# A change to a kernel

A Trainium2 kernel in raw Bass. Each change is traced through the code before it is run; then its result is given, and at the end why.

## The inputs

From the reference program:

~~~python
kernel_name = 'mk_seq_postln_d1_jaxref_r8_f9eae1'
_drawn_inputs = setup_inputs
def setup_inputs(seed: int=0):
    np.random.seed(seed)
    _w = jnp.asarray
    def _L0_attn_setup():
        import jax, jax.numpy as jnp
        import numpy as np
        import math
        B, S, HID = (2, 500, 128)
        H, W, STRIDE = (16, 64, 32)
        D = HID // H
        key = jax.random.key(seed)
        ks = jax.random.split(key, 10)
        std = 0.02
        inp = {'hidden_states': jax.random.normal(ks[0], (B, S, HID), dtype=jnp.float32), 'Wq': jax.random.normal(ks[1], (HID, HID), dtype=jnp.float32) * std, 'bq': jnp.zeros((HID,), dtype=jnp.float32), 'Wk': jax.random.normal(ks[2], (HID, HID), dtype=jnp.float32) * std, 'bk': jnp.zeros((HID,), dtype=jnp.float32), 'Wv': jax.random.normal(ks[3], (HID, HID), dtype=jnp.float32) * std, 'bv': jnp.zeros((HID,), dtype=jnp.float32), 'Wo': jax.random.normal(ks[4], (HID, HID), dtype=jnp.float32) * std, 'bo': jnp.zeros((HID,), dtype=jnp.float32), 'pos_bias': jax.random.normal(ks[5], (H, W, W), dtype=jnp.float32) * std}
        return inp
    _L0_attn_in = _L0_attn_setup()
    def _L0_ffn_setup():
        import jax, jax.numpy as jnp
        import numpy as np
        TOP_K = 2
        key = jax.random.key(seed)
        k0, k1, k2, k3, k4 = jax.random.split(key, 5)
        B, S, D, H, E = (4, 256, 128, 256, 8)
        x = jax.random.normal(k0, (B, S, D), dtype=jnp.float32)
        router_w = jax.random.normal(k1, (E, D), dtype=jnp.float32) * D ** (-0.5)
        w_gate = jax.random.normal(k2, (E, D, H), dtype=jnp.float32) * D ** (-0.5)
        w_up = jax.random.normal(k3, (E, D, H), dtype=jnp.float32) * D ** (-0.5)
        w_down = jax.random.normal(k4, (E, H, D), dtype=jnp.float32) * H ** (-0.5)
        return {'x': x, 'router_w': router_w, 'w_gate': w_gate, 'w_up': w_up, 'w_down': w_down}
    _L0_ffn_in = _L0_ffn_setup()
    _d = {'L0_attn_hidden_states': _L0_attn_in['hidden_states'], 'L0_attn_Wq': _L0_attn_in['Wq'], 'L0_attn_bq': _L0_attn_in['bq'], 'L0_attn_Wk': _L0_attn_in['Wk'], 'L0_attn_bk': _L0_attn_in['bk'], 'L0_attn_Wv': _L0_attn_in['Wv'], 'L0_attn_bv': _L0_attn_in['bv'], 'L0_attn_Wo': _L0_attn_in['Wo'], 'L0_attn_bo': _L0_attn_in['bo'], 'L0_attn_pos_bias': _L0_attn_in['pos_bias'], 'L0_ffn_router_w': _L0_ffn_in['router_w'], 'L0_ffn_w_gate': _L0_ffn_in['w_gate'], 'L0_ffn_w_up': _L0_ffn_in['w_up'], 'L0_ffn_w_down': _L0_ffn_in['w_down']}
    _x0 = _d['L0_attn_hidden_states']
    _d['L0_attn_hidden_states'] = jax.random.normal(jax.random.fold_in(jax.random.key(seed), 1), (32, 256, 128), dtype=_x0.dtype)
    del _x0
    return _d
def setup_inputs(seed=0):
    import zlib
    import numpy as np
    out = dict(_drawn_inputs(seed))
    spreads = {'L0_attn_bq': (0.0, 0.8),
     'L0_attn_bk': (0.0, 2.0),
     'L0_attn_bv': (0.0, 0.1),
     'L0_attn_bo': (0.0, 0.1)}
    factors = {'L0_attn_Wq': 7.716, 'L0_attn_Wk': 7.525, 'L0_attn_pos_bias': 26.638}
    for name, (base, spread) in spreads.items():
        noise = np.random.default_rng([zlib.crc32(name.encode()), seed]).standard_normal(out[name].shape)
        drawn = base * np.exp(spread * noise) if base else spread * noise
        out[name] = jnp.asarray(drawn.astype(out[name].dtype))
    for name, factor in factors.items():
        out[name] = (out[name] * factor).astype(out[name].dtype)
    return out
~~~

## The kernel

This version passes the check below. Parts that the changes do not touch are left out, as marked.

~~~python
from contextlib import ExitStack
import concourse.bass as bass
from concourse import mybir
F32 = mybir.dt.float32
F32R = mybir.dt.float32r
F16 = mybir.dt.float16
BF16 = mybir.dt.bfloat16
U32 = mybir.dt.uint32
I32 = mybir.dt.int32
ALU = mybir.AluOpType
ACT = mybir.ActivationFunctionType
AX_X = mybir.AxisListType.X
P = 128
B, S, DM = 32, 256, 128
H, W, STRIDE = 16, 64, 32
D = DM // H
E, HID = 8, 256
EPS = 1e-5
EULER = 2.718281828459045
SCALE = 1.0 / float(D) ** 0.5
STEPS = B // 2
TOK = 2 * S
TT = TOK // P
CHUNKS = B * S // TOK
N_TOK = B * S
TOP = 2
ROW = DM + 2
REGION = N_TOK + TOK
FULL = TOP * N_TOK // TOK
SPARE = E - 1
SLOT_CHUNKS = FULL + SPARE
AHEAD = 4
G = 4
C = 4
UNITS = [(0, 64), (128, 192), (256, 320), (384, 448), (32, 96), (288, 352), (160, 416)]
NU = len(UNITS)
SHARES = [(1.0, 0.5), (0.5, 0.5), (0.5, 1.0 / 3.0), (2.0 / 3.0, 1.0)]
TURNS = NU + 2
def share(first_token):
    w = (first_token % S) // STRIDE
    return 0 if w == 0 else 3 if w == 6 else 2 if w == 5 else 1
def place(j, g):
    return 4 * g + j
def build(nc, x, wq, bq, wk, bk, wv, bv, wo, bo, bias, bias_t, rw_t, wg, wu, wd, out):
    x1_dram = nc.dram_tensor("x1_dram", (B * S, DM), F32, kind="Internal").ap()
    scratch = nc.dram_tensor("scratch", (2, 2, 4, C, D * G, TOK), F16, kind="Internal").ap()
    slots = nc.dram_tensor("slots", (E * REGION + SPARE * TOK, ROW), F32, kind="Internal").ap()
    results = nc.dram_tensor("results", (TOP * N_TOK + (E + SPARE) * TOK, DM), F32, kind="Internal").ap()
    results_steps = results[0:TOP * N_TOK, :].rearrange("(i t p c) d -> i p t c d", t=TT, p=P, c=TOP)
    x_steps = x.rearrange("b s d -> (b s) d").rearrange("(i t p) d -> i p t d", t=TT, p=P)
    x1_steps = x1_dram.rearrange("(i t p) d -> i p t d", t=TT, p=P)
    out_steps = out.rearrange("b s d -> (b s) d").rearrange("(i t p) d -> i p t d", t=TT, p=P)
    with ExitStack() as ctx:
        def sb(name, shape, dt=F32):
            return ctx.enter_context(nc.sbuf_tensor(name, shape, dt))
        def sem(name):
            return ctx.enter_context(nc.semaphore(name))
        bank = [ctx.enter_context(nc.psum_tensor(f"bank{i}", [P, 512], F32)) for i in range(2)]
        score_ps = ctx.enter_context(nc.psum_tensor("score_ps", [P, 2, 512], F32))
        scoret_ps = ctx.enter_context(nc.psum_tensor("scoret_ps", [P, 2, 512], F32))
        o_ps = ctx.enter_context(nc.psum_tensor("o_ps", [P, 512], F32))
        ctx_ps = ctx.enter_context(nc.psum_tensor("ctx_ps", [P, 512], F32))
        ident = sb("ident", [P, P])
# ... lines 64 to 67 left out
        minus_half = sb("minus_half", [P, TT])
# ... lines 69 to 78 left out
        rows_sb = sb("rows_sb", [P, TOP, TT, ROW])
# ... lines 80 to 82 left out
        def sb(name, shape, dt=F32):
            return attention.enter_context(nc.sbuf_tensor(name, shape, dt))
# ... lines 85 to 104 left out
        x1_sb = sb("x1_sb", [P, 2, TT, P])
# ... lines 106 to 113 left out
        gate2 = sb("gate2", [P, TT, TOP])
        gsum, ginv = sb("gsum", [P, TT]), sb("ginv", [P, TT])
# ... lines 116 to 120 left out
        x1t_ps, x1t_ready, rows_made = sem("x1t_ps"), sem("x1t_ready"), sem("rows_made")
# ... lines 122 to 145 left out
        recip_done, norm_done = sem("recip_done"), sem("norm_done")
        ctx_done, ctxt_ready, wo_ps = sem("ctx_done"), sem("ctxt_ready"), sem("wo_ps")
        res_done, stats_done, mv_done = sem("res_done"), sem("stats_done"), sem("mv_done")
        ve_done, rstd_done, x1_done, x1_out = sem("ve_done"), sem("rstd_done"), sem("x1_done"), sem("x1_out")
        w_in, rw_in = sem("w_in"), sem("rw_in")
        w_high, w_low = sem("w_high"), sem("w_low")
        load_in, xt2_ps = [sem("load_in0"), sem("load_in1")], sem("xt2_ps")
        x_high, x_low, meta_taken = sem("x_high"), sem("x_low"), sem("meta_taken")
        tables, table_at, filled, made_tables = sem("tables"), sem("table_at"), sem("filled"), sem("made_tables")
        fill_made, tables_begun = sem("fill_made"), sem("tables_begun")
        gate_ps, up_ps, silu_done, h_done = sem("gate_ps"), sem("up_ps"), sem("silu_done"), sem("h_done")
        y_ps, scaled, result_out = sem("y_ps"), sem("scaled"), [sem("result_out0"), sem("result_out1")]
        final_in = [sem(f"final_in{n}") for n in range(AHEAD)]
        sum_done, acc_done = sem("sum_done"), sem("acc_done")
        stats2_done, mv2_done, ve2_done, rstd2_done, y_done, y_out = (
            sem(n) for n in ("stats2_done", "mv2_done", "ve2_done", "rstd2_done", "y_done", "y_out"))
        N_CONST = 8
        LINKS = 15
        def after(eng, semaphore, count):
            if not isinstance(count, int) or count > 0:
                eng.wait_ge(semaphore, count)
        def settle(eng):
            eng.nop(nofuse=True)
        def there(k):
            return not isinstance(k, int) or k < STEPS
        def all_steps(eng, step):
            for i in range(STEPS):
                step(i, i % 2, i == 0, i == STEPS - 1)
        def scatter(k):
            nc.gpsimd.wait_ge(chain, LINKS * (k + 1))
            settle(nc.gpsimd)
            nc.gpsimd.wait_ge(rows_made, k + 1)
            settle(nc.gpsimd)
            for c in range(TOP):
                for q in range(TT):
                    n = TT * c + q
                    nc.gpsimd.indirect_dma_start(slots, bass.IndirectOffsetOnAxis(ap=slot_at[:, n:n + 1], axis=0),
                                                 rows_sb[:, c, q, :], None).then_inc(scattered, 16)
        with nc.Block() as block:
            @block.sync
            def _(sp):
# ... lines 187 to 191 left out
                def load(k, par):
                    after(sp, xt_ps, k)
                    settle(sp)
                    after(sp, xb_ready, k - 1)
                    settle(sp)
                    sp.dma_start(x_sb[:, par, :, :], x_steps[k]).then_inc(x_in, 16)
# ... lines 198 to 226 left out
                def stacks_s(k, par):
                    after(sp, s_ready, NU * (k - 1))
                    settle(sp)
                    stacks(k, par, 0, s_stacked)
                def stacks_t(k, par):
                    after(sp, st_ready, NU * (k - 1))
                    settle(sp)
                    stacks(k, par, 1, t_stacked)
                def weights():
                    sp.dma_start(wgu_sb[:, :, 0:HID], wg.rearrange("e d h -> d e h")).then_inc(w_in, 16)
                    sp.dma_start(wgu_sb[:, :, HID:2 * HID], wu.rearrange("e d h -> d e h")).then_inc(w_in, 16)
                    sp.dma_start(wd_sb[:, :, :, :], wd.rearrange("e (n p) d -> p e n d", p=P)).then_inc(w_in, 16)
# ... lines 239 to 242 left out
                    settle(sp)
                    for a in range(2):
                        sp.dma_start(max_rows[a:a + 1, :, :], maxt_sb[:, 64 * a:64 * a + 64]).then_inc(rows_in, 16)
                def store(k, par):
                    sp.wait_ge(x1_done, k + 1)
                    settle(sp)
                    sp.dma_start(x1_steps[k], x1_sb[:, par, :, :]).then_inc(x1_out, 16)
                def step(i, par, first, last):
                    if there(i + 1):
                        stacks_t(i + 1, 1 - par)
                    if there(i + 3):
                        load(i + 3, 1 - par)
                    if not first:
                        store(i - 1, 1 - par)
                    if there(i + 2):
                        halves_out(i + 2, par)
                        stacks_s(i + 2, par)
                    if there(i + 1):
                        rows(i + 1)
# ... lines 262 to 272 left out
                for n in range(SPARE):
                    at = E * REGION + n * TOK
                    sp.dma_start(slots[at:at + TOK, :].rearrange("(t p) c -> p t c", p=P), fill[:, n, :, :]).then_inc(filled, 16)
                all_steps(sp, step)
                store(STEPS - 1, 1)
                sp.wait_ge(x1_out, 16 * STEPS)
            @block.gpsimd
            def _(pool):
                count = [0]
                def link(ins):
                    count[0] += 1
                    ins.then_inc(made, 1)
                    pool.wait_ge(made, count[0])
# ... lines 286 to 305 left out
                def split(k):
                    after(pool, scratched, 16 * 2 * C * k)
                    for n in range(2):
# ... lines 309 to 311 left out
                        pool.wait_ge(halves, 4 * k + 2 * n + 1)
                        pool.tensor_tensor(qk_hl[:, n, 1, :], qk_f[:, n, :], qk_hl[:, n, 0, :], ALU.subtract).then_inc(halves, 1)
                def norm(k, par):
                    pool.wait_ge(mv_done, k + 1)
                    settle(pool)
                    pool.tensor_scalar(ve[:, :], mean_var[:, :, 1], EPS, None, ALU.add).then_inc(ve_done, 1)
                    pool.wait_ge(ve_done, k + 1)
                    pool.tensor_tensor(rstd[:, :], ve[:, :], minus_half[:, :], ALU.pow).then_inc(rstd_done, 1)
                    pool.wait_ge(rstd_done, k + 1)
                    after(pool, x1_out, 16 * k)
                    settle(pool)
                    for t in range(TT):
                        last = pool.tensor_scalar(x1_sb[:, par, t, :], res[:, t, :], mean_var[:, t, 0:1], rstd[:, t:t + 1],
                                                  ALU.subtract, ALU.mult)
                    last.then_inc(x1_done, 1)
                def powers(k):
                    pool.wait_ge(neg_done, k + 1)
                    settle(pool)
                    pool.tensor_tensor(expo[:, :], euler[:, :], neg_top[:, :], ALU.pow).then_inc(expo_done, 1)
                def step(i, par, first, last):
                    if not first:
                        norm(i - 1, 1 - par)
                    if there(i + 1):
                        add_bias(i + 1, 1 - par)
                    if there(i + 2):
                        split(i + 2)
                    if not first:
                        powers(i - 1)
                        scatter(i - 1)
# ... lines 341 to 440 left out
            def _(dve):
# ... lines 442 to 481 left out
                def link(ins, k, n):
                    ins.then_inc(chain, 1)
                    dve.wait_ge(chain, LINKS * k + n)
                    settle(dve)
# ... lines 486 to 503 left out
                def gates(k):
# ... lines 505 to 510 left out
                    link(dve.reciprocal(ginv[:, :], gsum[:, :]), k, 10)
                    after(dve, scattered, 16 * TOP * TT * k)
                    settle(dve)
                    last = dve.tensor_tensor(rows_sb[:, :, :, DM], gate2[:, :, :].rearrange("p t c -> p c t"),
                                             ginv[:, :].unsqueeze(1).to_broadcast([P, TOP, TT]), ALU.mult)
                    if not (isinstance(k, int) and k == 0):
                        last = dve.tensor_scalar(rows_sb[:, :, :, DM + 1], rows_sb[:, :, :, DM + 1], float(TOP * TOK), None,
                                                 ALU.add)
# ... lines 519 to 760 left out
        def sb(name, shape, dt=F32):
            return ctx.enter_context(nc.sbuf_tensor(name, shape, dt))
# ... lines 763 to 776 left out
        expert_f, first_f, used, unused, spare_at, at_f = (sb(n, [P, SLOT_CHUNKS]) for n in
                                                            ("expert_f", "first_f", "used", "unused", "spare_at", "at_f"))
        expert_at, first_at = sb("expert_at", [P, SLOT_CHUNKS], I32), sb("first_at", [P, SLOT_CHUNKS], I32)
        xin = sb("xin", [P, 2, TT, ROW])
        x_hi, x_lo = sb("x_hi", [P, 2, TOK], F32R), sb("x_lo", [P, 2, TOK], F32R)
        meta = sb("meta", [P, 2, TT, 2])
        silu_sb = sb("silu_sb", [P, 2, TOK])
        h_sb = sb("h_sb", [P, 2, 2, TOK])
        scaled_sb = sb("scaled_sb", [P, 2, TT, DM])
        result_at = [sb(f"result_at{n}", [P, TT], U32) for n in range(2)]
        with nc.Block() as block:
            def table_value(eng, table, s, largest):
                at = table[0:1, s:s + 1] if isinstance(s, int) else table[0:1, bass.ds(s, 1)]
                return eng.value_load(at, min_val=0, max_val=largest)
            def all_chunks(eng, chunk):
                chunk(0, 0, 0)
                chunk(1, 1, 0)
                pairs = (SLOT_CHUNKS - 3) // 2
                with eng.Fori(1, pairs) as t:
                    chunk(2 * t, 0, t)
                    chunk(2 * t + 1, 1, t)
                for s in range(2 * pairs, SLOT_CHUNKS):
                    chunk(s, s % 2, s // 2)
            @block.sync
            def _(sp):
                sp.wait_ge(fill_made, 3)
                for e in range(0, E, 2):
                    at = sp.value_load(fill_at[0:1, e:e + 1], min_val=REGION * e, max_val=REGION * e + N_TOK)
                    sp.dma_start(slots[bass.ds(at, TOK), :].rearrange("(t p) c -> p t c", p=P),
                                 fill[:, e, :, :]).then_inc(filled, 16)
                sp.wait_ge(filled, 16 * (SPARE + E))
                sp.wait_ge(scattered, 16 * TOP * TT * STEPS)
                sp.wait_ge(tables, 1)
                def load(s, par):
                    after(sp, xt2_ps, s - 1)
                    settle(sp)
                    after(sp, meta_taken, s - 1)
                    settle(sp)
                    at = table_value(sp, first_at, s, E * REGION + (SPARE - 1) * TOK)
                    sp.dma_start(xin[:, par, :, :],
                                 slots[bass.ds(at, TOK), :].rearrange("(t p) c -> p t c", p=P)).then_inc(load_in[par], 16)
                def chunk(s, par, pair):
                    load(s, par)
                all_chunks(sp, chunk)
            @block.gpsimd
            def _(pool):
                pool.iota(region[:, :], pattern=[[REGION, E]], base=0, channel_multiplier=0,
                          allow_small_or_imprecise_dtypes=True).then_inc(table_at, 1)
                pool.iota(marks[:, :, :], pattern=[[0, E], [TOK, CHUNKS]], base=0, channel_multiplier=0,
                          allow_small_or_imprecise_dtypes=True).then_inc(table_at, 1)
                pool.iota(upto[:, :, :], pattern=[[1, E], [-1, E]], base=0, channel_multiplier=0,
                          allow_small_or_imprecise_dtypes=True).then_inc(table_at, 1)
                pool.iota(number[:, :, :], pattern=[[1, SLOT_CHUNKS], [0, E]], base=0, channel_multiplier=0,
                          allow_small_or_imprecise_dtypes=True).then_inc(table_at, 1)
                scatter(STEPS - 1)
                def chunk(s, par, pair):
                    pool.wait_ge(scaled, s + 1)
                    settle(pool)
                    for t in range(TT):
                        pool.indirect_dma_start(results, bass.IndirectOffsetOnAxis(ap=result_at[par][:, t:t + 1], axis=0),
                                                scaled_sb[:, par, t, :], None).then_inc(result_out[par], 16)
                all_chunks(pool, chunk)
                for par in range(2):
                    pool.wait_ge(result_out[par], 16 * TT * ((SLOT_CHUNKS + 1 - par) // 2))
            @block.scalar
            def _(act):
                def high(s, par):
                    act.wait_ge(xt2_ps, s + 1)
                    after(act, up_ps, 2 * (s - 1))
                    settle(act)
                    act.copy(x_hi[:, par, :], bank[par][:, :]).then_inc(x_high, 1)
                def weights_high(s, par):
                    e = table_value(act, expert_at, s, E - 1)
                    after(act, up_ps, 2 * (s - 1))
                    settle(act)
                    act.copy(wgu_hi[:, par, :], wgu_sb[:, e, :]).then_inc(w_high, 1)
                def silu(s, hh):
                    act.wait_ge(gate_ps, 2 * s + hh + 1)
                    after(act, h_done, 2 * s + hh - 1)
                    act.activation(silu_sb[:, hh, :], (score_ps, scoret_ps)[hh][:, 0, :], ACT.Silu).then_inc(silu_done, 1)
                def chunk(s, par, pair):
                    silu(s, 0)
                    if not (isinstance(s, int) and s == SLOT_CHUNKS - 1):
                        weights_high(s + 1, 1 - par)
                        high(s + 1, 1 - par)
                    silu(s, 1)
                for e in range(1, E, 2):
                    at = act.value_load(fill_at[0:1, e:e + 1], min_val=REGION * e, max_val=REGION * e + N_TOK)
                    act.dma_start(slots[bass.ds(at, TOK), :].rearrange("(t p) c -> p t c", p=P),
                                  fill[:, e, :, :]).then_inc(filled, 16)
                act.wait_ge(w_in, 48)
                act.wait_ge(tables, 1)
                weights_high(0, 0)
                high(0, 0)
                all_chunks(act, chunk)
            @block.vector
            def _(dve):
                done = [0]
                def link(ins):
                    done[0] += 1
                    ins.then_inc(made_tables, 1)
                    dve.wait_ge(made_tables, done[0])
# ... lines 879 to 908 left out
                def weights_low(s, par):
                    e = table_value(dve, expert_at, s, E - 1)
                    dve.wait_ge(w_high, s + 1)
                    after(dve, up_ps, 2 * (s - 1))
                    settle(dve)
                    dve.tensor_tensor(wgu_lo[:, par, :], wgu_sb[:, e, :], wgu_hi[:, par, :].bitcast(F32),
                                      ALU.subtract).then_inc(w_low, 1)
                def low(s, par):
                    dve.wait_ge(x_high, s + 1)
                    after(dve, up_ps, 2 * (s - 1))
                    settle(dve)
                    dve.tensor_tensor(x_lo[:, par, :], bank[par][:, :], x_hi[:, par, :].bitcast(F32),
                                      ALU.subtract).then_inc(x_low, 1)
                def hidden(s, b, hh):
                    dve.wait_ge(silu_done, 2 * s + hh + 1)
                    dve.wait_ge(up_ps, 2 * s + hh + 1)
                    after(dve, y_ps, s - 1)
                    dve.tensor_tensor(h_sb[:, b, hh, :], silu_sb[:, hh, :], (score_ps, scoret_ps)[hh][:, 1, :],
                                      ALU.mult).then_inc(h_done, 1)
                def scale(s, par, pair):
                    dve.wait_ge(y_ps, s + 1)
                    after(dve, result_out[par], 16 * TT * pair)
                    settle(dve)
                    y = (o_ps, ctx_ps)[par]
                    dve.wait_ge(meta_taken, s + 1)
                    settle(dve)
                    dve.tensor_copy(result_at[par][:, :], meta[:, par, :, 1])
                    for t in range(TT):
                        last = dve.tensor_scalar(scaled_sb[:, par, t, :], y[:, t * P:(t + 1) * P],
                                                 meta[:, par, t, 0:1], None, ALU.mult)
                    last.then_inc(scaled, 1)
                def chunk(s, par, pair):
                    after(dve, scaled, s - 1)
                    settle(dve)
                    dve.tensor_copy(meta[:, par, :, :], xin[:, par, :, DM:ROW]).then_inc(meta_taken, 1)
                    hidden(s, par, 0)
                    if not (isinstance(s, int) and s == SLOT_CHUNKS - 1):
                        weights_low(s + 1, 1 - par)
                        low(s + 1, 1 - par)
                    hidden(s, par, 1)
                    if not (isinstance(s, int) and s == 0):
                        scale(s - 1, 1 - par, pair - 1 + par)
                weights_low(0, 0)
                low(0, 0)
                all_chunks(dve, chunk)
                scale(SLOT_CHUNKS - 1, (SLOT_CHUNKS - 1) % 2, (SLOT_CHUNKS - 1) // 2)
            @block.tensor
            def _(pe):
                pe.wait_ge(w_in, 48)
                pe.wait_ge(tables, 1)
                def turn(s, par, t):
                    pe.wait_ge(load_in[par], 16 * (t + 1))
                    after(pe, x_low, s - 1)
                    for q in range(TT):
                        last = pe.transpose(bank[par][:, q * P:(q + 1) * P], xin[:, par, q, 0:DM], ident[:, :])
                    last.then_inc(xt2_ps, 1)
                def gate_up(s, par, hh):
                    after(pe, h_done, 2 * s + hh - 1)
                    if hh == 0:
                        pe.wait_ge(x_low, s + 1)
                        pe.wait_ge(w_low, s + 1)
                    for n, signal in ((0, gate_ps), (1, up_ps)):
                        cols = slice(n * HID + hh * P, n * HID + hh * P + P)
                        out_ps = (score_ps, scoret_ps)[hh][:, n, :]
                        pe.matmul(out_ps, wgu_hi[:, par, cols], x_lo[:, par, :], start=True, stop=False)
                        pe.matmul(out_ps, wgu_lo[:, par, cols], x_hi[:, par, :], start=False, stop=False)
                        pe.matmul(out_ps, wgu_hi[:, par, cols], x_hi[:, par, :], start=False, stop=True).then_inc(signal, 1)
                def down(s, par):
                    e = table_value(pe, expert_at, s, E - 1)
                    pe.wait_ge(h_done, 2 * s + 2)
                    after(pe, scaled, s - 1)
                    y = (o_ps, ctx_ps)[par]
                    for t in range(TT):
                        cols = slice(t * P, (t + 1) * P)
                        for c in range(2):
                            last = pe.matmul(y[:, cols], h_sb[:, par, c, cols], wd_sb[:, e, c, :],
                                             start=(c == 0), stop=(c == 1))
                    last.then_inc(y_ps, 1)
                def chunk(s, par, pair):
                    gate_up(s, par, 0)
                    if not (isinstance(s, int) and s == SLOT_CHUNKS - 1):
                        turn(s + 1, 1 - par, pair + par)
                    gate_up(s, par, 1)
                    if not (isinstance(s, int) and s == 0):
                        down(s - 1, 1 - par)
                turn(0, 0, 0)
                all_chunks(pe, chunk)
                down(SLOT_CHUNKS - 1, (SLOT_CHUNKS - 1) % 2)
        final_x = sb("final_x", [P, AHEAD, TT, DM])
        final_y = sb("final_y", [P, AHEAD, TT, TOP, DM])
        total_sb = sb("total_sb", [P, AHEAD, TT, DM])
        stats2, mv2 = sb("stats2", [P, TT, 6]), sb("mv2", [P, 2, TT, 2])
        ve2, rstd2 = sb("ve2", [P, TT]), sb("rstd2", [P, 2, TT])
        y_sb = sb("y_sb", [P, 2, TT, DM])
        with nc.Block() as block:
            @block.sync
            def _(sp):
                def load(k, par):
                    after(sp, acc_done, k + 1 - AHEAD)
                    sp.dma_start(final_x[:, par, :, :], x1_steps[k]).then_inc(final_in[par], 16)
                    sp.dma_start(final_y[:, par, :, :, :], results_steps[k]).then_inc(final_in[par], 16)
                for k in range(CHUNKS):
                    load(k, k % AHEAD)
            @block.gpsimd
            def _(pool):
                def choices(k, buf):
                    pool.wait_ge(final_in[buf], 32 * (k // AHEAD + 1))
                    after(pool, y_done, k + 1 - AHEAD)
                    pool.tensor_tensor(total_sb[:, buf, :, :], final_y[:, buf, :, 0, :], final_y[:, buf, :, 1, :],
                                       ALU.add).then_inc(sum_done, 1)
                choices(0, 0)
                for k in range(CHUNKS):
                    if k + 1 < CHUNKS:
                        choices(k + 1, (k + 1) % AHEAD)
                    after(pool, rstd2_done, k)
                    pool.wait_ge(mv2_done, k + 1)
                    pool.tensor_scalar(ve2[:, :], mv2[:, k % 2, :, 1], EPS, None, ALU.add).then_inc(ve2_done, 1)
                    pool.wait_ge(ve2_done, k + 1)
                    after(pool, y_done, k - 1)
                    pool.tensor_tensor(rstd2[:, k % 2, :], ve2[:, :], minus_half[:, :], ALU.pow).then_inc(rstd2_done, 1)
            @block.scalar
            def _(act):
                for k in range(CHUNKS):
                    act.wait_ge(y_done, k + 1)
                    after(act, y_out, 16 * k)
                    act.dma_start(out_steps[k], y_sb[:, k % 2, :, :]).then_inc(y_out, 16)
                act.wait_ge(y_out, 16 * CHUNKS)
            @block.vector
            def _(dve):
                def normalise_out(k, par):
                    buf = k % AHEAD
                    dve.wait_ge(rstd2_done, k + 1)
                    after(dve, y_out, 16 * (k - 1))
                    for t in range(TT):
                        last = dve.tensor_scalar(y_sb[:, par, t, :], total_sb[:, buf, t, :], mv2[:, par, t, 0:1],
                                                 rstd2[:, par, t:t + 1], ALU.subtract, ALU.mult)
                    last.then_inc(y_done, 1)
                for k in range(CHUNKS):
                    par, buf = k % 2, k % AHEAD
                    dve.wait_ge(sum_done, k + 1)
                    dve.tensor_tensor(total_sb[:, buf, :, :], total_sb[:, buf, :, :], final_x[:, buf, :, :],
                                      ALU.add).then_inc(acc_done, 1)
                    dve.wait_ge(acc_done, k + 1)
                    for t in range(TT):
                        last = dve.bn_stats(stats2[:, t, :], total_sb[:, buf, t, :])
                    last.then_inc(stats2_done, 1)
                    dve.wait_ge(stats2_done, k + 1)
                    after(dve, y_done, k - 1)
                    for t in range(TT):
                        last = dve.bn_aggr(mv2[:, par, t, :], stats2[:, t, :])
                    last.then_inc(mv2_done, 1)
                    if k:
                        normalise_out(k - 1, 1 - par)
                normalise_out(CHUNKS - 1, (CHUNKS - 1) % 2)
def kernel(**inputs):
    import numpy as np
    import concourse.bacc as bacc
# ... lines 1066 to 1075 left out
    bias = a["pos_bias"][order]
# ... lines 1077 to 1084 left out
    for name, v in arrays.items():
        v = np.ascontiguousarray(v)
        feeds[f"in_{name}"] = v
        args.append(nc.dram_tensor(f"in_{name}", v.shape, mb.dt.from_np(v.dtype), kind="ExternalInput").ap())
    args.append(nc.dram_tensor("out_0", (B, S, DM), mb.dt.float32, kind="ExternalOutput").ap())
# ... lines 1090 to 1093 left out
~~~

## The check

Each version is built for the chip and then run in the instruction-level simulator with its race detector on. The run must end, and the outputs must be finite and agree with the reference within bounds. A version can fail by a data race, a semaphore race, a deadlock, NaN or inf, wrong values, a read of memory that it has not written, or a refusal by the build. The simulator fills memory that was never written with NaN and refuses most reads of bytes that still belong to an earlier tile. The race detector takes semaphore waits and drains, with what follows from them, as order. Queue order serves between TensorE's matmuls and transposes, except in the row-tile case below; on another engine it does not order a compute instruction's write after an earlier compute instruction's read, whatever the distance. It also counts as data races, when nothing orders them, two engines on one PSUM bank and 32-partition quadrant, reads included; two matmuls from different row tiles of one tiling mode into one bank and quadrant; and two Pool instructions in which different Q7 cores both read or both write the same 16 partitions, the cores being counted from each operand's start partition. A wait on an engine's compute instruction covers its earlier compute instructions. Most reads of SBUF or PSUM bytes last written under another tensor's name are refused, padding included.

## Change 1, to the kernel above

~~~diff
--- before.py
+++ after.py
@@ -29,7 +29,8 @@
 FULL = TOP * N_TOK // TOK
 SPARE = E - 1
 SLOT_CHUNKS = FULL + SPARE
-AHEAD = 4
+AHEAD = 8
+XBUF = 4
 G = 4
 C = 4
 UNITS = [(0, 64), (128, 192), (256, 320), (384, 448), (32, 96), (288, 352), (160, 416)]
@@ -42,14 +43,12 @@
 def place(j, g):
     return 4 * g + j
 def build(nc, x, wq, bq, wk, bk, wv, bv, wo, bo, bias, bias_t, rw_t, wg, wu, wd, out):
-    x1_dram = nc.dram_tensor("x1_dram", (B * S, DM), F32, kind="Internal").ap()
     scratch = nc.dram_tensor("scratch", (2, 2, 4, C, D * G, TOK), F16, kind="Internal").ap()
     slots = nc.dram_tensor("slots", (E * REGION + SPARE * TOK, ROW), F32, kind="Internal").ap()
     results = nc.dram_tensor("results", (TOP * N_TOK + (E + SPARE) * TOK, DM), F32, kind="Internal").ap()
-    results_steps = results[0:TOP * N_TOK, :].rearrange("(i t p c) d -> i p t c d", t=TT, p=P, c=TOP)
+    results_steps = results[0:TOP * N_TOK, :].rearrange("(i p t c) d -> i p (t c d)", t=TT, p=P, c=TOP)
     x_steps = x.rearrange("b s d -> (b s) d").rearrange("(i t p) d -> i p t d", t=TT, p=P)
-    x1_steps = x1_dram.rearrange("(i t p) d -> i p t d", t=TT, p=P)
-    out_steps = out.rearrange("b s d -> (b s) d").rearrange("(i t p) d -> i p t d", t=TT, p=P)
+    out_steps = out.rearrange("b s d -> (b s) d").rearrange("(i p t) d -> i p (t d)", t=TT, p=P)
     with ExitStack() as ctx:
         def sb(name, shape, dt=F32):
             return ctx.enter_context(nc.sbuf_tensor(name, shape, dt))
@@ -146,17 +145,17 @@
         recip_done, norm_done = sem("recip_done"), sem("norm_done")
         ctx_done, ctxt_ready, wo_ps = sem("ctx_done"), sem("ctxt_ready"), sem("wo_ps")
         res_done, stats_done, mv_done = sem("res_done"), sem("stats_done"), sem("mv_done")
-        ve_done, rstd_done, x1_done, x1_out = sem("ve_done"), sem("rstd_done"), sem("x1_done"), sem("x1_out")
+        ve_done, rstd_done, x1_done = sem("ve_done"), sem("rstd_done"), sem("x1_done")
         w_in, rw_in = sem("w_in"), sem("rw_in")
         w_high, w_low = sem("w_high"), sem("w_low")
-        load_in, xt2_ps = [sem("load_in0"), sem("load_in1")], sem("xt2_ps")
+        load_in, xt2_ps = [sem(f"load_in{n}") for n in range(XBUF)], sem("xt2_ps")
         x_high, x_low, meta_taken = sem("x_high"), sem("x_low"), sem("meta_taken")
         tables, table_at, filled, made_tables = sem("tables"), sem("table_at"), sem("filled"), sem("made_tables")
         fill_made, tables_begun = sem("fill_made"), sem("tables_begun")
         gate_ps, up_ps, silu_done, h_done = sem("gate_ps"), sem("up_ps"), sem("silu_done"), sem("h_done")
         y_ps, scaled, result_out = sem("y_ps"), sem("scaled"), [sem("result_out0"), sem("result_out1")]
         final_in = [sem(f"final_in{n}") for n in range(AHEAD)]
-        sum_done, acc_done = sem("sum_done"), sem("acc_done")
+        sum_done, shift2_done = sem("sum_done"), sem("shift2_done")
         stats2_done, mv2_done, ve2_done, rstd2_done, y_done, y_out = (
             sem(n) for n in ("stats2_done", "mv2_done", "ve2_done", "rstd2_done", "y_done", "y_out"))
         N_CONST = 8
@@ -243,17 +242,11 @@
                     settle(sp)
                     for a in range(2):
                         sp.dma_start(max_rows[a:a + 1, :, :], maxt_sb[:, 64 * a:64 * a + 64]).then_inc(rows_in, 16)
-                def store(k, par):
-                    sp.wait_ge(x1_done, k + 1)
-                    settle(sp)
-                    sp.dma_start(x1_steps[k], x1_sb[:, par, :, :]).then_inc(x1_out, 16)
                 def step(i, par, first, last):
                     if there(i + 1):
                         stacks_t(i + 1, 1 - par)
                     if there(i + 3):
                         load(i + 3, 1 - par)
-                    if not first:
-                        store(i - 1, 1 - par)
                     if there(i + 2):
                         halves_out(i + 2, par)
                         stacks_s(i + 2, par)
@@ -274,8 +267,6 @@
                     at = E * REGION + n * TOK
                     sp.dma_start(slots[at:at + TOK, :].rearrange("(t p) c -> p t c", p=P), fill[:, n, :, :]).then_inc(filled, 16)
                 all_steps(sp, step)
-                store(STEPS - 1, 1)
-                sp.wait_ge(x1_out, 16 * STEPS)
             @block.gpsimd
             def _(pool):
                 count = [0]
@@ -318,7 +309,7 @@
                     pool.wait_ge(ve_done, k + 1)
                     pool.tensor_tensor(rstd[:, :], ve[:, :], minus_half[:, :], ALU.pow).then_inc(rstd_done, 1)
                     pool.wait_ge(rstd_done, k + 1)
-                    after(pool, x1_out, 16 * k)
+                    after(pool, rows_made, k - 1)
                     settle(pool)
                     for t in range(TT):
                         last = pool.tensor_scalar(x1_sb[:, par, t, :], res[:, t, :], mean_var[:, t, 0:1], rstd[:, t:t + 1],
@@ -511,8 +502,10 @@
                     link(dve.reciprocal(ginv[:, :], gsum[:, :]), k, 10)
                     after(dve, scattered, 16 * TOP * TT * k)
                     settle(dve)
-                    last = dve.tensor_tensor(rows_sb[:, :, :, DM], gate2[:, :, :].rearrange("p t c -> p c t"),
-                                             ginv[:, :].unsqueeze(1).to_broadcast([P, TOP, TT]), ALU.mult)
+                    last = dve.scalar_tensor_tensor(out=rows_sb[:, :, :, DM], in0=gate2[:, :, :].rearrange("p t c -> p c t"),
+                                                    scalar=float(TOP),
+                                                    in1=ginv[:, :].unsqueeze(1).to_broadcast([P, TOP, TT]),
+                                                    op0=ALU.mult, op1=ALU.mult)
                     if not (isinstance(k, int) and k == 0):
                         last = dve.tensor_scalar(rows_sb[:, :, :, DM + 1], rows_sb[:, :, :, DM + 1], float(TOP * TOK), None,
                                                  ALU.add)
@@ -777,26 +770,27 @@
         expert_f, first_f, used, unused, spare_at, at_f = (sb(n, [P, SLOT_CHUNKS]) for n in
                                                             ("expert_f", "first_f", "used", "unused", "spare_at", "at_f"))
         expert_at, first_at = sb("expert_at", [P, SLOT_CHUNKS], I32), sb("first_at", [P, SLOT_CHUNKS], I32)
-        xin = sb("xin", [P, 2, TT, ROW])
+        xin = sb("xin", [P, XBUF, TT, ROW])
         x_hi, x_lo = sb("x_hi", [P, 2, TOK], F32R), sb("x_lo", [P, 2, TOK], F32R)
         meta = sb("meta", [P, 2, TT, 2])
         silu_sb = sb("silu_sb", [P, 2, TOK])
         h_sb = sb("h_sb", [P, 2, 2, TOK])
         scaled_sb = sb("scaled_sb", [P, 2, TT, DM])
         result_at = [sb(f"result_at{n}", [P, TT], U32) for n in range(2)]
+        final_y = sb("final_y", [P, AHEAD, TT, TOP, DM])
         with nc.Block() as block:
             def table_value(eng, table, s, largest):
                 at = table[0:1, s:s + 1] if isinstance(s, int) else table[0:1, bass.ds(s, 1)]
                 return eng.value_load(at, min_val=0, max_val=largest)
             def all_chunks(eng, chunk):
-                chunk(0, 0, 0)
-                chunk(1, 1, 0)
-                pairs = (SLOT_CHUNKS - 3) // 2
-                with eng.Fori(1, pairs) as t:
-                    chunk(2 * t, 0, t)
-                    chunk(2 * t + 1, 1, t)
-                for s in range(2 * pairs, SLOT_CHUNKS):
-                    chunk(s, s % 2, s // 2)
+                for s in range(XBUF):
+                    chunk(s, s % 2, s // 2, s, 0)
+                quads = SLOT_CHUNKS // XBUF
+                with eng.Fori(1, quads) as t:
+                    for j in range(XBUF):
+                        chunk(XBUF * t + j, j % 2, 2 * t + j // 2, j, t)
+                for s in range(XBUF * quads, SLOT_CHUNKS):
+                    chunk(s, s % 2, s // 2, s % XBUF, s // XBUF)
             @block.sync
             def _(sp):
                 sp.wait_ge(fill_made, 3)
@@ -807,17 +801,21 @@
                 sp.wait_ge(filled, 16 * (SPARE + E))
                 sp.wait_ge(scattered, 16 * TOP * TT * STEPS)
                 sp.wait_ge(tables, 1)
-                def load(s, par):
-                    after(sp, xt2_ps, s - 1)
-                    settle(sp)
-                    after(sp, meta_taken, s - 1)
+                def load(s, buf):
+                    after(sp, scaled, s + 1 - XBUF)
                     settle(sp)
                     at = table_value(sp, first_at, s, E * REGION + (SPARE - 1) * TOK)
-                    sp.dma_start(xin[:, par, :, :],
-                                 slots[bass.ds(at, TOK), :].rearrange("(t p) c -> p t c", p=P)).then_inc(load_in[par], 16)
-                def chunk(s, par, pair):
-                    load(s, par)
+                    sp.dma_start(xin[:, buf, :, :],
+                                 slots[bass.ds(at, TOK), :].rearrange("(t p) c -> p t c", p=P)).then_inc(load_in[buf], 16)
+                def chunk(s, par, pair, buf, quad):
+                    load(s, buf)
                 all_chunks(sp, chunk)
+                for par in range(2):
+                    sp.wait_ge(result_out[par], 16 * TT * ((SLOT_CHUNKS + 1 - par) // 2))
+                    settle(sp)
+                for k in range(AHEAD):
+                    sp.dma_start(final_y[:, k, :, :, :].rearrange("p t c d -> p (t c d)"),
+                                 results_steps[k]).then_inc(final_in[k], 16)
             @block.gpsimd
             def _(pool):
                 pool.iota(region[:, :], pattern=[[REGION, E]], base=0, channel_multiplier=0,
@@ -829,15 +827,13 @@
                 pool.iota(number[:, :, :], pattern=[[1, SLOT_CHUNKS], [0, E]], base=0, channel_multiplier=0,
                           allow_small_or_imprecise_dtypes=True).then_inc(table_at, 1)
                 scatter(STEPS - 1)
-                def chunk(s, par, pair):
+                def chunk(s, par, pair, buf, quad):
                     pool.wait_ge(scaled, s + 1)
                     settle(pool)
                     for t in range(TT):
                         pool.indirect_dma_start(results, bass.IndirectOffsetOnAxis(ap=result_at[par][:, t:t + 1], axis=0),
                                                 scaled_sb[:, par, t, :], None).then_inc(result_out[par], 16)
                 all_chunks(pool, chunk)
-                for par in range(2):
-                    pool.wait_ge(result_out[par], 16 * TT * ((SLOT_CHUNKS + 1 - par) // 2))
             @block.scalar
             def _(act):
                 def high(s, par):
@@ -854,7 +850,7 @@
                     act.wait_ge(gate_ps, 2 * s + hh + 1)
                     after(act, h_done, 2 * s + hh - 1)
                     act.activation(silu_sb[:, hh, :], (score_ps, scoret_ps)[hh][:, 0, :], ACT.Silu).then_inc(silu_done, 1)
-                def chunk(s, par, pair):
+                def chunk(s, par, pair, buf, quad):
                     silu(s, 0)
                     if not (isinstance(s, int) and s == SLOT_CHUNKS - 1):
                         weights_high(s + 1, 1 - par)
@@ -925,7 +921,7 @@
                     after(dve, y_ps, s - 1)
                     dve.tensor_tensor(h_sb[:, b, hh, :], silu_sb[:, hh, :], (score_ps, scoret_ps)[hh][:, 1, :],
                                       ALU.mult).then_inc(h_done, 1)
-                def scale(s, par, pair):
+                def scale(s, par, pair, buf):
                     dve.wait_ge(y_ps, s + 1)
                     after(dve, result_out[par], 16 * TT * pair)
                     settle(dve)
@@ -934,33 +930,34 @@
                     settle(dve)
                     dve.tensor_copy(result_at[par][:, :], meta[:, par, :, 1])
                     for t in range(TT):
-                        last = dve.tensor_scalar(scaled_sb[:, par, t, :], y[:, t * P:(t + 1) * P],
-                                                 meta[:, par, t, 0:1], None, ALU.mult)
+                        last = dve.scalar_tensor_tensor(out=scaled_sb[:, par, t, :], in0=y[:, t * P:(t + 1) * P],
+                                                        scalar=meta[:, par, t, 0:1], in1=xin[:, buf, t, 0:DM],
+                                                        op0=ALU.mult, op1=ALU.add)
                     last.then_inc(scaled, 1)
-                def chunk(s, par, pair):
+                def chunk(s, par, pair, buf, quad):
                     after(dve, scaled, s - 1)
                     settle(dve)
-                    dve.tensor_copy(meta[:, par, :, :], xin[:, par, :, DM:ROW]).then_inc(meta_taken, 1)
+                    dve.tensor_copy(meta[:, par, :, :], xin[:, buf, :, DM:ROW]).then_inc(meta_taken, 1)
                     hidden(s, par, 0)
                     if not (isinstance(s, int) and s == SLOT_CHUNKS - 1):
                         weights_low(s + 1, 1 - par)
                         low(s + 1, 1 - par)
                     hidden(s, par, 1)
                     if not (isinstance(s, int) and s == 0):
-                        scale(s - 1, 1 - par, pair - 1 + par)
+                        scale(s - 1, 1 - par, pair - 1 + par, (buf - 1) % XBUF)
                 weights_low(0, 0)
                 low(0, 0)
                 all_chunks(dve, chunk)
-                scale(SLOT_CHUNKS - 1, (SLOT_CHUNKS - 1) % 2, (SLOT_CHUNKS - 1) // 2)
+                scale(SLOT_CHUNKS - 1, (SLOT_CHUNKS - 1) % 2, (SLOT_CHUNKS - 1) // 2, (SLOT_CHUNKS - 1) % XBUF)
             @block.tensor
             def _(pe):
                 pe.wait_ge(w_in, 48)
                 pe.wait_ge(tables, 1)
-                def turn(s, par, t):
-                    pe.wait_ge(load_in[par], 16 * (t + 1))
+                def turn(s, par, buf, t):
+                    pe.wait_ge(load_in[buf], 16 * (t + 1))
                     after(pe, x_low, s - 1)
                     for q in range(TT):
-                        last = pe.transpose(bank[par][:, q * P:(q + 1) * P], xin[:, par, q, 0:DM], ident[:, :])
+                        last = pe.transpose(bank[par][:, q * P:(q + 1) * P], xin[:, buf, q, 0:DM], ident[:, :])
                     last.then_inc(xt2_ps, 1)
                 def gate_up(s, par, hh):
                     after(pe, h_done, 2 * s + hh - 1)
@@ -984,82 +981,78 @@
                             last = pe.matmul(y[:, cols], h_sb[:, par, c, cols], wd_sb[:, e, c, :],
                                              start=(c == 0), stop=(c == 1))
                     last.then_inc(y_ps, 1)
-                def chunk(s, par, pair):
+                def chunk(s, par, pair, buf, quad):
                     gate_up(s, par, 0)
                     if not (isinstance(s, int) and s == SLOT_CHUNKS - 1):
-                        turn(s + 1, 1 - par, pair + par)
+                        turn(s + 1, 1 - par, (buf + 1) % XBUF, quad + (buf + 1) // XBUF)
                     gate_up(s, par, 1)
                     if not (isinstance(s, int) and s == 0):
                         down(s - 1, 1 - par)
-                turn(0, 0, 0)
+                turn(0, 0, 0, 0)
                 all_chunks(pe, chunk)
                 down(SLOT_CHUNKS - 1, (SLOT_CHUNKS - 1) % 2)
-        final_x = sb("final_x", [P, AHEAD, TT, DM])
-        final_y = sb("final_y", [P, AHEAD, TT, TOP, DM])
-        total_sb = sb("total_sb", [P, AHEAD, TT, DM])
-        stats2, mv2 = sb("stats2", [P, TT, 6]), sb("mv2", [P, 2, TT, 2])
-        ve2, rstd2 = sb("ve2", [P, TT]), sb("rstd2", [P, 2, TT])
-        y_sb = sb("y_sb", [P, 2, TT, DM])
+        total_sb = sb("total_sb", [P, 4, TT, DM])
+        stats2, mv2 = sb("stats2", [P, 2, TT, 6]), sb("mv2", [P, 4, TT, 2])
+        ve2, rstd2, shift2 = sb("ve2", [P, TT]), sb("rstd2", [P, 4, TT]), sb("shift2", [P, 4, TT])
+        y_sb = sb("y_sb", [P, 4, TT, DM])
         with nc.Block() as block:
             @block.sync
             def _(sp):
-                def load(k, par):
-                    after(sp, acc_done, k + 1 - AHEAD)
-                    sp.dma_start(final_x[:, par, :, :], x1_steps[k]).then_inc(final_in[par], 16)
-                    sp.dma_start(final_y[:, par, :, :, :], results_steps[k]).then_inc(final_in[par], 16)
                 for k in range(CHUNKS):
-                    load(k, k % AHEAD)
+                    if k + AHEAD < CHUNKS:
+                        sp.wait_ge(sum_done, k + 1)
+                        sp.dma_start(final_y[:, k, :, :, :].rearrange("p t c d -> p (t c d)"),
+                                     results_steps[k + AHEAD]).then_inc(final_in[k], 16)
+                    sp.wait_ge(y_done, k + 1)
+                    sp.dma_start(out_steps[k], y_sb[:, k % 4, :, :].rearrange("p t d -> p (t d)")).then_inc(y_out, 16)
+                sp.wait_ge(y_out, 16 * CHUNKS)
             @block.gpsimd
             def _(pool):
-                def choices(k, buf):
-                    pool.wait_ge(final_in[buf], 32 * (k // AHEAD + 1))
-                    after(pool, y_done, k + 1 - AHEAD)
-                    pool.tensor_tensor(total_sb[:, buf, :, :], final_y[:, buf, :, 0, :], final_y[:, buf, :, 1, :],
-                                       ALU.add).then_inc(sum_done, 1)
-                choices(0, 0)
                 for k in range(CHUNKS):
-                    if k + 1 < CHUNKS:
-                        choices(k + 1, (k + 1) % AHEAD)
+                    pool.wait_ge(mv2_done, k + 1)
                     after(pool, rstd2_done, k)
-                    pool.wait_ge(mv2_done, k + 1)
-                    pool.tensor_scalar(ve2[:, :], mv2[:, k % 2, :, 1], EPS, None, ALU.add).then_inc(ve2_done, 1)
+                    pool.tensor_scalar(ve2[:, :], mv2[:, k % 4, :, 1], float(TOP * TOP) * EPS, None, ALU.add).then_inc(ve2_done, 1)
                     pool.wait_ge(ve2_done, k + 1)
-                    after(pool, y_done, k - 1)
-                    pool.tensor_tensor(rstd2[:, k % 2, :], ve2[:, :], minus_half[:, :], ALU.pow).then_inc(rstd2_done, 1)
+                    after(pool, y_done, k - 3)
+                    pool.tensor_tensor(rstd2[:, k % 4, :], ve2[:, :], minus_half[:, :], ALU.pow).then_inc(rstd2_done, 1)
             @block.scalar
             def _(act):
                 for k in range(CHUNKS):
-                    act.wait_ge(y_done, k + 1)
-                    after(act, y_out, 16 * k)
-                    act.dma_start(out_steps[k], y_sb[:, k % 2, :, :]).then_inc(y_out, 16)
-                act.wait_ge(y_out, 16 * CHUNKS)
+                    act.wait_ge(shift2_done, k + 1)
+                    after(act, y_out, 16 * (k - 3))
+                    for t in range(TT):
+                        last = act.activation(y_sb[:, k % 4, t, :], total_sb[:, k % 4, t, :], ACT.Identity,
+                                              bias=shift2[:, k % 4, t:t + 1], scale=rstd2[:, k % 4, t:t + 1])
+                    last.then_inc(y_done, 1)
             @block.vector
             def _(dve):
-                def normalise_out(k, par):
-                    buf = k % AHEAD
+                def choices(k):
+                    dve.wait_ge(final_in[k % AHEAD], 16 * (k // AHEAD + 1))
+                    after(dve, y_done, k - 3)
+                    dve.tensor_tensor(total_sb[:, k % 4, :, :], final_y[:, k % AHEAD, :, 0, :], final_y[:, k % AHEAD, :, 1, :],
+                                      ALU.add).then_inc(sum_done, 1)
+                def shift(k):
                     dve.wait_ge(rstd2_done, k + 1)
-                    after(dve, y_out, 16 * (k - 1))
-                    for t in range(TT):
-                        last = dve.tensor_scalar(y_sb[:, par, t, :], total_sb[:, buf, t, :], mv2[:, par, t, 0:1],
-                                                 rstd2[:, par, t:t + 1], ALU.subtract, ALU.mult)
-                    last.then_inc(y_done, 1)
+                    after(dve, y_done, k - 3)
+                    dve.scalar_tensor_tensor(out=shift2[:, k % 4, :], in0=mv2[:, k % 4, :, 0], scalar=-1.0,
+                                             in1=rstd2[:, k % 4, :], op0=ALU.mult, op1=ALU.mult).then_inc(shift2_done, 1)
+                choices(0)
                 for k in range(CHUNKS):
-                    par, buf = k % 2, k % AHEAD
                     dve.wait_ge(sum_done, k + 1)
-                    dve.tensor_tensor(total_sb[:, buf, :, :], total_sb[:, buf, :, :], final_x[:, buf, :, :],
-                                      ALU.add).then_inc(acc_done, 1)
-                    dve.wait_ge(acc_done, k + 1)
-                    for t in range(TT):
-                        last = dve.bn_stats(stats2[:, t, :], total_sb[:, buf, t, :])
+                    after(dve, mv2_done, k - 1)
+                    for t in range(TT):
+                        last = dve.bn_stats(stats2[:, k % 2, t, :], total_sb[:, k % 4, t, :])
                     last.then_inc(stats2_done, 1)
+                    if k + 1 < CHUNKS:
+                        choices(k + 1)
                     dve.wait_ge(stats2_done, k + 1)
-                    after(dve, y_done, k - 1)
-                    for t in range(TT):
-                        last = dve.bn_aggr(mv2[:, par, t, :], stats2[:, t, :])
+                    after(dve, shift2_done, k - 3)
+                    for t in range(TT):
+                        last = dve.bn_aggr(mv2[:, k % 4, t, :], stats2[:, k % 2, t, :])
                     last.then_inc(mv2_done, 1)
                     if k:
-                        normalise_out(k - 1, 1 - par)
-                normalise_out(CHUNKS - 1, (CHUNKS - 1) % 2)
+                        shift(k - 1)
+                shift(CHUNKS - 1)
 def kernel(**inputs):
     import numpy as np
     import concourse.bacc as bacc
~~~

### Trace

1. The diff, in order.
 - `AHEAD` becomes 8 and `XBUF = 4` is new.
 - `x1_dram` and `x1_steps` go. `results_steps` and `out_steps` become "(i p t ...)" views.
 - Semaphores: `x1_out` and `acc_done` go, `load_in` has four, `shift2_done` is new.
 - SP `store` and its final wait go. Pool `norm` waits on `rows_made`.
 - `gates` multiplies the gate by `TOP` with `scalar_tensor_tensor`.
 - `xin` gets four buffers. `final_y` moves ahead of block 2. `all_chunks` runs in fours.
 - SP `load` waits on `scaled` only. SP waits for `result_out` and preloads `final_y`.
 - `scale` adds `xin`. `turn` takes `buf`.
 - Block 3: four-deep `total_sb`, `mv2`, `rstd2`, `shift2` and `y_sb`; two-deep `stats2`. SP reloads and stores, DVE sums, and ACT normalises.

2. Views. Old result row: ((4i+t)·128+p)·2+c. New: ((128i+p)·4+t)·2+c. Both index 2·token+c, and `out_steps` uses token 512i+4p+t as well. The old x1 view, which would have disagreed, is gone. Consistent.

3. Arithmetic. Each choice stores 2·g·y + x1, so the pair sums to 2·(x1 + ffn). The variance is four times as large and `float(TOP * TOP) * EPS` matches. ACT computes total·rstd − mean·rstd. The normalised value is the old one.

4. `x1_sb` reuse. Removed with `store` is the wait on `x1_out`. Does `norm(k)` overwrite buffer k−2 too soon? `norm(k)` runs in Pool step k+1, after `scatter(k-1)` in step k. That scatter waits for `chain` ≥ 15·k and `rows_made` ≥ k. The new wait asks only for k−1, already met. The row-making and transpose lines are left out; the printed waits for step k−1 are stronger than what the two-buffer reuse names, and no store reads `x1_sb` any longer.

5. `gates`: in0 and in1 are both [P,2,4] SBUF views starting at partition 0, and the scalar is an immediate. Legal. The wait on `scattered` still stands before it.

6. Chunk loop. `SLOT_CHUNKS` = 32+7 = 39. First s = 0..3. `quads` = 9, and the loop runs t = 1..8, s = 4..35, then 36..38. The old loop with 18 pairs also ended before 36, so the end is exclusive. For t=3, j=1: s=13, pair=6, buf=1, correct. For s=3, `turn(4, 0, 0, 1)` waits `load_in[0]` ≥ 32, the second load of that buffer. For s=38, buf=2 and quad=9; its load is the tenth on `load_in[2]`, and `turn(38)` waits 16·10.

7. `xin` reuse. `load(s)` waits `scaled` ≥ s−3, so scale(s−4) is done. That scale follows `meta_taken` and `y_ps` of s−4, hence the transposes too. At s=4 the count is 1. Loads sharing one `load_in` are s and s−4, never both in flight. DVE's first read of `xin` for s follows `low(s)`, which follows `x_high`, `xt2_ps` and `load_in`. Covered. Could it hang? `turn(s)` is in PE chunk s−1, while scale(s−4) is in DVE chunk s−3, earlier. No cycle.

8. `scale` operands: y in PSUM as in0, `xin` in SBUF as in1, and a [P,1] SBUF scalar. One PSUM tensor input, as the Trainium skill allows on VectorE. The index for scale(s−1) is (buf−1)%4; for buf=0 it is 3. Right.

9. Space. `xin` +4160 B, `final_y` +16384, `final_x` −8192, `y_sb` +4096, small tables extra: about 16.5 KiB more. The large tensors of this phase sum to roughly 110–136 KiB against about 208. Left-out declarations prevent a full total, but no printed figure comes near the limit.

10. Preload. SP waits `result_out[0]` ≥ 64·20 and `result_out[1]` ≥ 64·19, the full totals. Pool's removed waits were the same two. `final_y` is allocated before the block and each of eight buffers has its own semaphore. Reload of buffer k waits `sum_done` ≥ k+1, after its sum. choices(8) waits `final_in[0]` ≥ 32, with load 0 already complete. Closed.

11. Block 3 buffers at k=4. choices(4) waits `y_done` ≥ 1, so ACT has read total 0. bn_aggr waits `shift2_done` ≥ 1, which covers Pool's read of the old `mv2` through `rstd2_done`. Pool waits `y_done` ≥ 1 before `rstd2[0]`. shift(4) waits the same. `stats2[k%2]` waits `mv2_done` ≥ k−1. `ve2` waits `rstd2_done` ≥ k. Each dependency has a wait.

12. Hang in block 3? At iteration k DVE's choices(k+1) needs `y_done` ≥ k−2, whose shift(k−3) was issued at iteration k−2. SP at k waits for `sum_done` k+1 and `y_done` k+1, neither of which needs a later SP instruction. No cycle.

13. `y_sb` reuse. ACT at k executes `after(act, y_out, 16 * (k - 3))` and writes `y_sb[:, k % 4]`, read by output DMA k−4. SP issues `sp.dma_start(out_steps[k], ...).then_inc(y_out, 16)` after only `y_done` ≥ k+1. Does anything complete DMA 0 before DMA 1 is issued? The old ACT queue had `after(act, y_out, 16 * k)` before each start. That wait is gone, and SP waits on `y_out` only at the end.

14. Run by hand: ACT finishes k=0..3 with no `y_out` wait (counts −48 to 0). `y_done` reaches 4 and SP may issue DMAs 0, 1, 2 and 3, all on `y_out`. ACT at k=4 waits for 16. Sixteen increments can come from a mix, say 10 of DMA 0 and 6 of DMA 1. The Trainium skill says that the engines finish independently, that completion is not FIFO per issuing engine, and that two DMAs in flight sharing one semaphore can pass such a wait early. At k=5 the wait for 32 is met the same way.

15. Can another wait close it? The reload wait on `sum_done` concerns inputs. `final_in` belongs to other DMAs. `shift2_done` and `y_done` are reached without any output DMA finishing. None closes it. The consequence would be ACT overwriting `y_sb[:, 0]` while DMA 0 reads it, but the first thing wrong is the wait that different increments meet.

16. Weighing. The slot loop, `xin`, the algebra and the other tail buffers hold. The fault is `y_out`: one semaphore with up to four stores in flight and partial-count waits. Inputs in the same code use one semaphore per buffer, so they do not share it. The forecast is a semaphore race; the overlap on `y_sb` as a data race is its second face. What remains uncertain is whether the detector treats stores from one queue as ordered.

Verdict before the run: it fails with a semaphore race (chance of passing: 17 in 100).

### Result

The version failed with a semaphore race.

~~~text
SemaphoreRace: Activation (I-15774) waits for semaphore $190 y_out >= 16, which can be met by SP (I-15611) (incremented it to 16) and also by SP (I-15623) (incremented it to 64): on hardware the wait may pass after either.
~~~

## Trying a fix

Steps 13 and 14 found this: Activation I-15774 waiting for `y_out` >= 16 is ACT at k=4. SP I-15611 (to 16) and I-15623 (to 64) are the first and fourth stores. Each `y_sb` buffer needs its own semaphore, as `final_in` has.

~~~diff
--- before.py
+++ after.py
@@ -157,6 +157,7 @@
         final_in = [sem(f"final_in{n}") for n in range(AHEAD)]
         sum_done, shift2_done = sem("sum_done"), sem("shift2_done")
-        stats2_done, mv2_done, ve2_done, rstd2_done, y_done, y_out = (
-            sem(n) for n in ("stats2_done", "mv2_done", "ve2_done", "rstd2_done", "y_done", "y_out"))
+        stats2_done, mv2_done, ve2_done, rstd2_done, y_done = (
+            sem(n) for n in ("stats2_done", "mv2_done", "ve2_done", "rstd2_done", "y_done"))
+        y_out = [sem(f"y_out{n}") for n in range(4)]
         N_CONST = 8
         LINKS = 15
@@ -1005,6 +1006,8 @@
                                      results_steps[k + AHEAD]).then_inc(final_in[k], 16)
                     sp.wait_ge(y_done, k + 1)
-                    sp.dma_start(out_steps[k], y_sb[:, k % 4, :, :].rearrange("p t d -> p (t d)")).then_inc(y_out, 16)
-                sp.wait_ge(y_out, 16 * CHUNKS)
+                    sp.dma_start(out_steps[k], y_sb[:, k % 4, :, :].rearrange("p t d -> p (t d)")).then_inc(y_out[k % 4], 16)
+                for n in range(4):
+                    sp.wait_ge(y_out[n], 16 * (CHUNKS // 4))
+                    settle(sp)
             @block.gpsimd
             def _(pool):
@@ -1020,5 +1023,5 @@
                 for k in range(CHUNKS):
                     act.wait_ge(shift2_done, k + 1)
-                    after(act, y_out, 16 * (k - 3))
+                    after(act, y_out[k % 4], 16 * (k // 4))
                     for t in range(TT):
                         last = act.activation(y_sb[:, k % 4, t, :], total_sb[:, k % 4, t, :], ACT.Identity,
~~~

Store k is issued after `y_done` k+1, hence after ACT at k waited for store k−4. Each semaphore then has one store in flight, and 16·(k//4) counts only finished ones. `CHUNKS` is 16, so each final wait is 64. Three semaphores are added; the printed number $190 is well under 256. A fault hidden behind this one, likeliest in the left-out readers of `x1_sb`, remains the main risk, and a small one. Chance of passing: 87 in 100.

The patched version passed the check.

The run confirms that a semaphore per `y_sb` slot cures the race, though the patched version was not run on a chip. The patch gives up nothing of the change: SP may still have four stores in flight. The try's "needs its own semaphore" is too strong, since a completion wait before each store would also do, at the cost of that overlap. No other printed place shows the slip.

## Why change 1 failed

The deciding rule is from the Trainium skill's DMA page: engines finish independently, and DMAs in flight on one semaphore can let a partial count pass early. A chip could therefore overwrite `y_sb` while store 0 reads it (not run).

The kernel before the change also used one `y_out`. There ACT ran `after(act, y_out, 16 * k)` before each start, so only one store was in flight.

The trace in hindsight. The forecast was right, and steps 13 and 14 decided it.

Step 16 is false in "up to four stores in flight". That bound holds before the first wait only; four stores at four increments each meet `y_out` ≥ 16 with none finished, and store 4 then makes five.

Step 16's doubt whether the detector treats stores of one queue as ordered is settled: that queue did not save the wait.

Step 4 leans on left-out transpose and row lines. Step 9's "roughly 110–136 KiB" is an estimate without all declarations; the patched version, which built and passed, shows that the space suffices.

To carry over. When stores move to another queue or a buffer ring gets deeper, check how many DMAs can be in flight on each semaphore before every wait. A wait is safe when every increment that it does not count is ordered after the wait, or after the increments that it counts. One semaphore per slot, or a completion wait before the next DMA starts, are two ways to get that.
